# A change to a kernel

A Trainium2 kernel in raw Bass. Each change is traced through the code before it is run; then its result is given, and at the end why.

## The inputs

The reference program's inputs, by name, type and shape:

~~~text
x: float32 [4, 512, 128]
ctx_1024: float32 [4, 77, 128]
L0_ffn_gate_w: float32 [128, 8]
L0_ffn_bias: float32 [8]
L0_ffn_up_w: float32 [8, 128, 512]
L0_ffn_up_b: float32 [8, 512]
L0_ffn_down_w: float32 [8, 512, 128]
L0_ffn_down_b: float32 [8, 128]
L0_ffn_sw_up: float32 [128, 512]
L0_ffn_sb_up: float32 [512]
L0_ffn_sw_down: float32 [512, 128]
L0_ffn_sb_down: float32 [128]
~~~

## The kernel

This version passes the check below. Parts that the changes do not touch are left out, as marked.

~~~python
from contextlib import ExitStack
import concourse.bass as bass
from concourse import mybir
F32 = mybir.dt.float32
F16 = mybir.dt.float16
BF16 = mybir.dt.bfloat16
U32 = mybir.dt.uint32
ALU = mybir.AluOpType
ACT = mybir.ActivationFunctionType
AX_X = mybir.AxisListType.X
P = 128
B, S, H = 4, 512, 128
SMALL = 77
TILES = B * S // P
TPB = S // P
BLOCKS = 16
W = S // BLOCKS
STEPS = SMALL + BLOCKS - 1
LANES = B * BLOCKS
DIST_BOUNDS = 0, 4, 16, 40, STEPS
PAIRS = 2 * (W + 1)
SHIP_BOUNDS = 0, 40, 62, 86, STEPS
PER = 3
QS = -(-(SMALL + 1) // PER)
ABOVE = PER * QS - SMALL
GROUP = 32
READ_BOUNDS = 0, *((s - BLOCKS + ABOVE + 1) // PER for s in SHIP_BOUNDS[2:-1]), QS
LOW = 4 * S
LAG = 14
TERMS = 3
PAD = BLOCKS - 1
PITCH = B * S
DRAM_ROWS = SMALL + 2 * PAD + (B - 1) * BLOCKS
CHOICE_PITCH = 2 * PITCH
D_PIECES = 11
BIG = 1e30
EPS = 1e-5
E, TOP = 8, 2
I = 4 * H
NCH = I // P
SLOTS = 2
Y_SLOTS = 4
HALVES = 2
ET = 2 * P
PARTS = ET // P
TILES_EACH = B * S // ET
CAPACITY = B * S + ET
PAD_ROW = E * CAPACITY
POOL_PATH = B - 1
ROW_HOMES = 6
ROUTED = (0, TPB), (TPB, TILES)
EXPERT_TILES = (TOP * B * S + E * (ET - 1)) // ET
WSCALE = 256.0
OUT_SCALE = 0.1
def build(nc, x, ctx_in, gate_w, gate_b, up_w, up_b, down_w, down_b, sw_up, sb_up, sw_down, sb_down, out):
    with ExitStack() as stack:
        def sb(name, shape, dt=F32):
            return stack.enter_context(nc.sbuf_tensor(name, shape, dt))
        def sem(name):
            return stack.enter_context(nc.semaphore(name))
        banks = [stack.enter_context(nc.psum_tensor(f"bank{i}", [P, 512], F32)) for i in range(8)]
        arena_a = sb("arena_a", [P, STEPS * (W + 1)])
        arena_b = sb("arena_b", [P, max((STEPS + 1) * (W + 1), (B - 1) * NCH * S // 2)])
        arena_c = sb("arena_c", [P, STEPS * (W + 1)])
        arena_d = sb("arena_d", [P, STEPS * PAIRS])
        dsk = arena_a[0:LANES, :].rearrange("l (s w) -> l s w", w=W + 1)
        cost = arena_b[0:LANES, 0:(STEPS + 1) * (W + 1)].rearrange(
            "l (s w) -> l s w", w=W + 1)
        best = arena_c[0:LANES, :].rearrange("l (s w) -> l s w", w=W + 1)
        arena_f = sb("arena_f", [P, STEPS * PAIRS])
        arena_g = sb("arena_g", [P, (STEPS + 1) * PAIRS])
        choice = arena_f[0:LANES, 0:STEPS * W].bitcast(F16).rearrange("l (s a w) -> l s a w", a=2, w=W)
        goes_left, goes_diag = choice[:, :, 0, :], choice[:, :, 1, :]
        row_plane = arena_f[:, 3 * B * S // 2:3 * B * S // 2 + PER * S].bitcast(F16)
        row_choice = row_plane.rearrange("p (t k a c) -> p t k a c", t=PER, a=2, c=W)
        edge = sb("edge", [LANES, 2])
# ... lines 77 to 96 left out
        y2 = x_sb
        yT = arena_f[:, 0:B * S].rearrange("p (b s) -> p b s", s=S)
        ysqT = arena_f[:, B * S:2 * B * S].rearrange("p (b s) -> p b s", s=S)
        ctxm2T = sb("ctxm2T", [P, B, SMALL])
        ctxsq = sb("ctxsq", [SMALL, H])
# ... lines 102 to 107 left out
        def piece(n):
            return arena_d[:, n * I:(n + 1) * I] if n < D_PIECES else arena_g[:, (n - D_PIECES) * I:(n - D_PIECES + 1) * I]
        exits = arena_b[:, 0:PER * S].bitcast(F16).rearrange("p (k s) -> p k s", k=PER)
        def halves(arena, first, n=1):
            return arena[:, first * S // 2:(first + n) * S // 2].bitcast(F16)
# ... lines 113 to 128 left out
        up_hi = sb("up_hi", [P, (E + 1) * I], F16)
        up_lo = sb("up_lo", [P, (E + 1) * I], F16)
        down_hi = sb("down_hi", [P, (E + 1) * I], F16)
        down_lo = sb("down_lo", [P, (E + 1) * I], F16)
# ... lines 133 to 155 left out
        carry_on = [sb(f"carry_on{i}", [P, E, t1 - t0]) for i, (t0, t1) in enumerate(ROUTED)]
        first_row = sb("first_row", [P, len(ROUTED) + 1, E])
        thresholds = sb("thresholds", [P, E, TILES_EACH])
        tile_no = sb("tile_no", [P, EXPERT_TILES])
# ... lines 160 to 175 left out
        tile_expert = sb("tile_expert", [1, EXPERT_TILES], U32)
        yT_hi = arena_a[:, 0:TILES * P // 2].bitcast(F16)
        yT_lo = arena_a[:, TILES * P // 2:TILES * P].bitcast(F16)
        by_token = arena_b[:, 0:TILES * H], arena_c[:, 0:TILES * H]
        accT = arena_d[:, 0:B * S]
        bias_of_tile = arena_a[:, 0:TILES * H]
        def within(arena, start, shape, dt=F32):
            n = 1
            for m in shape:
                n *= m
            n = n // 2 if dt == F16 else n
            view = arena[:, start:start + n]
            view = view.bitcast(F16) if dt == F16 else view
            names = " ".join("abc"[:len(shape)])
            sizes = dict(zip("abc", shape))
            return view.rearrange(f"p ({names}) -> p {names}", **sizes), start + n
        x_flat = x_sb[:].rearrange("p n d -> p (n d)")
        result, at = within(x_flat, 0, (B, TPB, H))
        hid, at = within(arena_f, 0, (SLOTS, HALVES, I * PARTS // HALVES))
        hid_hi, at = within(arena_d, TILES * H, (SLOTS, HALVES, I * PARTS // HALVES), F16)
        shared_hi = [within(arena_b, b * NCH * S // 2, (NCH, S), F16)[0] for b in range(B - 1)]
        shared_hi.append(within(arena_f, 2 * B * S, (NCH, S), F16)[0])
        y_row, at = within(arena_d, at, (Y_SLOTS, PARTS, H))
        S_LAST = at
        xT, at = within(arena_a, TILES * P, (SLOTS, HALVES * ET), F16)
        x_row, at = within(arena_f, B * S, (ROW_HOMES, PARTS * (H + 2)))
        x_row = x_row.rearrange("p k (n d) -> p k n d", n=PARTS)
        hid_lo, at = within(arena_g, 0, (SLOTS, HALVES, I * PARTS // HALVES), F16)
        shared_g, at = within(arena_g, at, (2, S))
        shared_lo = []
        for b in range(B - 1):
            half, at = within(arena_g, at, (NCH, S), F16)
            shared_lo.append(half)
        shared_lo.append(within(arena_d, S_LAST, (NCH, S), F16)[0])
        row_and_place2, at = within(arena_c, 0, (TILES, H + 2))
        weight = row_and_place[:, :, H + 1], row_and_place2[:, :, H + 1]
        peak = sb("peak", [P, B, TPB])
        peak_eps = sb("peak_eps", [P, B, TPB])
        inv_peak = sb("inv_peak", [P, B, TPB])
        dist_dram = nc.dram_tensor("dist_dram", (DRAM_ROWS, PITCH), F32, kind="Internal")
        choice_dram = nc.dram_tensor("choice_dram", (DRAM_ROWS, CHOICE_PITCH), F16, kind="Internal")
        sorted_dram = nc.dram_tensor("sorted_dram", (PAD_ROW + ET, H + 2), F32, kind="Internal")
        expert_dram = nc.dram_tensor("expert_dram", (TOP * B * S, H), F32, kind="Internal")
# ... lines 219 to 241 left out
        dist_out = sem("dist_out")
        dsk_in = [sem(f"dsk_in{k}") for k in range(len(DIST_BOUNDS) - 1)]
        lanes_ready = sem("lanes_ready")
        inputs_ready = sem("inputs_ready")
# ... lines 246 to 313 left out
        path_by_pool = sem("path_by_pool")
        x_row_in = [sem(f"x_row_in{k}") for k in range(ROW_HOMES)]
        xT_in_psum = sem("xT_in_psum")
        xT_by_dve = sem("xT_by_dve")
# ... lines 318 to 323 left out
        y_row_ready = sem("y_row_ready")
        y_row_out = [sem(f"y_row_out{k}") for k in range(Y_SLOTS)]
        s_up_done = sem("s_up_done")
        s_gelu_done = sem("s_gelu_done")
        s_hi_ready = sem("s_hi_ready")
        s_hi_by_dve = sem("s_hi_by_dve")
        s_hid_ready = sem("s_hid_ready")
        s_down_done = sem("s_down_done")
        accT_ready = sem("accT_ready")
        total_in_psum = sem("total_in_psum")
        by_token_in = [sem(f"by_token_in{b}") for b in range(B)]
        tail = sem("tail")
        peak_ready = sem("peak_ready")
        result_ready = sem("result_ready")
        scaled_by_act = sem("scaled_by_act")
        out_done = sem("out_done")
        x_tiles = x.rearrange("b (n p) d -> b p n d", p=P)
        out_tiles = out.rearrange("b (n p) d -> b p n d", p=P)
        UP_BANK = 0
        XT_BANKS = 4, 7
        S_DOWN_BANKS = 2, 3
        S_UP_BANKS = 0, 1
        GATES_BANK = 4
        RANK_BANKS = 4, 5
        Y_BANKS = 5, 6
        SPLIT_BANKS = 5, 6
        WALK_BANK = 4
        TERM_BANKS = 7, 4
        BOUNDS_BANK = 7
        def batch_tiles(b):
            return slice(b * TPB, (b + 1) * TPB)
        def group_list(g):
            return list(range(g * TPB, (g + 1) * TPB))
        def skewed(dram, s0, s1):
            return bass.AP(tensor=dram, offset=(PAD + s0 - (BLOCKS - 1)) * PITCH + B * S - W,
                           ap=[[PITCH - W, LANES], [PITCH, s1 - s0], [1, W]])
        def matrix_rows(dram, r0, r1, b0=0, b1=B, c0=0, c1=S):
            return bass.AP(tensor=dram, offset=(PAD + r0 + BLOCKS * b0) * PITCH + (B - 1 - b0) * S + c0,
                           ap=[[PITCH, r1 - r0], [BLOCKS * PITCH - S, b1 - b0], [1, c1 - c0]])
        def tiles_of_yT(v, g):
            return v.rearrange("p (t c) -> p t c", c=P)[:, batch_tiles(g), :]
        def skewed_choice(s0, s1):
            return bass.AP(tensor=choice_dram, offset=(PAD + s0 - (BLOCKS - 1)) * CHOICE_PITCH + CHOICE_PITCH - 2 * W,
                           ap=[[CHOICE_PITCH - 2 * W, LANES], [CHOICE_PITCH, s1 - s0], [1, 2 * W]])
        def choice_rows(b, q0, q1):
            return bass.AP(tensor=choice_dram,
                           offset=(PAD + PER * q0 - ABOVE + BLOCKS * b) * CHOICE_PITCH + (B - 1 - b) * 2 * S,
                           ap=[[PER * CHOICE_PITCH, q1 - q0], [CHOICE_PITCH, PER], [1, 2 * S]])
        above_first = bass.AP(tensor=choice_dram, offset=(PAD - ABOVE) * CHOICE_PITCH + (B - 1) * 2 * S,
                              ap=[[BLOCKS * CHOICE_PITCH - 2 * S, B], [CHOICE_PITCH, ABOVE], [1, 2 * S]])
        def read_rows(engine, k, batches):
            q0, q1 = READ_BOUNDS[k - 1], READ_BOUNDS[k]
            for b in batches:
                engine.dma_start(row_plane[b * GROUP + q0:b * GROUP + q1, :].rearrange("q (t c) -> q t c", t=PER),
                                 choice_rows(b, q0, q1)).then_inc(rows_in, 16)
        def read_results(engine, k):
            for b in range(B):
                first = k * B * S + b * S
                engine.dma_start(by_token[k][:, b * S:(b + 1) * S].rearrange("p (n d) -> p n d", d=H),
                                 expert_dram.ap()[first:first + S, :].rearrange("(n p) d -> p n d", p=P)
                                 ).then_inc(by_token_in[b], 16)
        def cast_by_dve(n):
            return n >= 3 and n % 3 == 0
        def casts_by_act(n):
            return sum(not cast_by_dve(k) for k in range(n + 1))
        def summed(n):
            return banks[n // TPB][:, n % TPB * H:(n % TPB + 1) * H]
        def walk(engine, b, meet):
            at, kept, word = [slice(0, 1)], 0, slice(0, 1)
            for n in range(1, QS):
# ... lines 394 to 396 left out
                word = bass.ds(column, 1)
                at.append(bass.ds(column, 1))
                if n >= LAG:
                    if n == LAG:
# ... lines 401 to 409 left out
        def _(sp):
# ... lines 411 to 429 left out
            for e in range(E + 1):
                sp.dma_start(piece(2 * e), up_w[e] if e < E else sw_up).then_inc(stage_ld[e], 16)
                sp.dma_start(piece(2 * e + 1).rearrange("p (c d) -> p c d", d=H),
                             (down_w[e] if e < E else sw_down).rearrange("(c p) d -> p c d", p=P)
                             ).then_inc(stage_ld[e], 16)
            sp.wait_ge(rows_cleared, 1)
# ... lines 436 to 438 left out
            def ship(k):
                s0, s1 = SHIP_BOUNDS[k], SHIP_BOUNDS[k + 1]
                sp.wait_ge(compared, s1)
                sp.dma_start(skewed_choice(s0, s1), choice[:, s0:s1].rearrange("l s a w -> l s (a w)")
                             ).then_inc(choice_out[k], 16)
# ... lines 444 to 453 left out
            def load(j, k):
                first = sp.value_load(tile_row[0:1, j:j + 1], min_val=0, max_val=PAD_ROW)
                sp.dma_start(x_row[:, k], sorted_dram.ap()[bass.ds(first, ET), :].rearrange("(p n) d -> p n d", n=PARTS)
                             ).then_inc(x_row_in[k], 16)
            def pad(first):
                rows = sorted_dram.ap()[first, :].rearrange("(p n) d -> p n d", n=PARTS)
                sp.dma_start(rows, padding[:]).then_inc(pads_out, 16)
            sp.wait_ge(ffn_const_ready, 1)
            pad(slice(PAD_ROW, PAD_ROW + ET))
            for b in range(B):
                if b:
                    sp.wait_ge(row_lo_ready, b)
                else:
                    sp.wait_ge(row_lo_by_pool, 1)
                sp.dma_start(row_and_place2[:, batch_tiles(b), 0:H], row_and_place[:, batch_tiles(b), 0:H]
                             ).then_inc(second_in[b], 16)
            sp.wait_ge(ends_ready, 1)
            for e in range(E):
                pad(bass.ds(sp.value_load(end_row[0:1, e:e + 1], min_val=0, max_val=PAD_ROW - ET), ET))
            sp.wait_ge(table_ready, 2)
            sp.wait_ge(pads_out, 16 * (E + 1))
            sp.wait_ge(scattered, 16 * TOP * TILES)
            for j in range(EXPERT_TILES):
                if j >= ROW_HOMES:
                    done = j - ROW_HOMES
                    sp.wait_ge(y_row_out[done % Y_SLOTS], 16 * PARTS * (done // Y_SLOTS + 1))
                load(j, j % ROW_HOMES)
                if j == ROW_HOMES:
                    sp.wait_ge(bias_cleared, 1)
                if j >= ROW_HOMES and j < ROW_HOMES + TILES:
                    t = j - ROW_HOMES
                    sp.dma_start(bias_of_tile[t * E:(t + 1) * E, t * H:(t + 1) * H], down_b).then_inc(bias_in, 16)
            for k in range(Y_SLOTS):
                sp.wait_ge(y_row_out[k], 16 * PARTS * len(range(k, EXPERT_TILES, Y_SLOTS)))
            read_results(sp, 0)
            for b in range(B):
                sp.wait_ge(result_ready, b + 1)
                sp.dma_start(out_tiles[b], result[:, b, :, :]).then_inc(out_done, 16)
            sp.wait_ge(out_done, 16 * B)
        @block.gpsimd
        def _(pool):
            pool.memset(ident[:], 0.0).then_inc(pool_step, 1)
            pool.memset(ones[:], 1.0)
            pool.memset(eps[:], EPS)
            pool.wait_ge(pool_step, 1)
            pool.affine_select(out=ident[:], in_=ident[:], compare_op=ALU.not_equal, fill=1.0, base=0,
                               pattern=[[-1, P]], channel_multiplier=1).then_inc(const_ready, 1)
            pool.memset(big[:], BIG).then_inc(big_ready, 1)
            pool.memset(best[:, :, 0], BIG)
            pool.memset(cost[:, 0, :], BIG)
            pool.memset(ends[:], 0.0).then_inc(pool_step, 1)
            pool.wait_ge(pool_step, 2)
# ... lines 506 to 562 left out
            def meet(q, column):
                group = slice(GROUP, 2 * GROUP)
                return pool.tensor_copy(met_at[group, q, :].unsqueeze(2), exits[group, :, column])
# ... lines 566 to 569 left out
            pool.tensor_scalar(held[:, POOL_PATH], columns[0:SMALL], bounds[:, 0, POOL_PATH:POOL_PATH + 1],
                               bounds[:, 1, POOL_PATH:POOL_PATH + 1], ALU.max, ALU.min).then_inc(pool_held, 1)
            pool.wait_ge(pool_held, 1)
            pool.tensor_tensor(held[:, POOL_PATH], held[:, POOL_PATH], columns[0:SMALL], ALU.subtract).then_inc(pool_held, 1)
# ... lines 574 to 604 left out
        def _(act):
# ... lines 606 to 653 left out
            def keep(to, row, a, scale, done):
                act.activation(to.rearrange("p (k c) -> p k c", c=W), row_choice[:, row, :, a, :], ACT.Copy, scale=scale
                               ).then_inc(done, 1)
            act.wait_ge(rows_in, 16 * B * (len(READ_BOUNDS) - 1))
            keep(stays[0], 0, 0, 1.0, stays_ready)
            for row in range(1, PER):
                keep(lowered[row], row, 1, -LOW / 2, lowered_ready)
                keep(stays[row], row, 0, 1.0, stays_ready)
            def meet(q, column):
                group = slice(0, GROUP)
                return act.activation(met_at[group, q, :].unsqueeze(2), exits[group, :, column], ACT.Copy)
            act.wait_ge(whole_exits_ready, 1)
            walk(act, 0, meet).then_inc(walked_by_act, 1)
            def keep_sum(b):
                act.activation(x2[:, batch_tiles(b), :], banks[b][:].rearrange("p (n d) -> p n d", d=H), ACT.Copy
                               ).then_inc(x2_ready, 1)
            def deviation(g):
                t = batch_tiles(g)
                act.wait_ge(var2_ready, g + 1)
                act.activation(sd[:, t], mv[:, t, 1], ACT.Sqrt, bias=eps[:]).then_inc(sd2_ready, 1)
            def normalise(g):
                act.wait_ge(shift_ready, g + 1)
                for t in group_list(g):
                    act.activation(y2[:, t, :], summed(t), ACT.Identity, bias=shift[:, t:t + 1],
                                   scale=rstd[:, t:t + 1]).then_inc(y2_ready, 1)
            def turned_high(g):
                act.wait_ge(y2T_in_psum, g + 1)
                act.activation(tiles_of_yT(yT_hi, g), banks[4 + g][:].rearrange("p (b t) -> p b t", t=P),
                               ACT.Copy).then_inc(y2T_hi_ready, 1)
            def high_rows(g):
                act.wait_ge(y2_ready, TPB * (g + 1))
                act.activation(row_hi[:, batch_tiles(g)], y2[:, batch_tiles(g), :], ACT.Copy).then_inc(row_hi_ready, 1)
            def squash(i):
                t = slice(*ROUTED[i])
                act.wait_ge(logits_ready, i + 1)
                act.activation(score[:, t], logits[:, t], ACT.Sigmoid).then_inc(score_ready, 1)
# ... lines 690 to 698 left out
            turned_high(1)
            normalise(2)
            normalise(3)
            turned_high(2)
            turned_high(3)
            high_rows(1)
            squash(1)
            high_rows(2)
            high_rows(3)
            for b in range(B):
                keep_sum(b)
            def shared():
                def keep_down(b):
                    act.wait_ge(s_down_done, b + 1)
                    act.activation(accT[:, b * S:(b + 1) * S], banks[S_DOWN_BANKS[b % 2]][:], ACT.Identity,
                                   bias=shared_b[:]).then_inc(accT_ready, 1)
                for n in range(B * NCH):
                    act.wait_ge(s_up_done, n + 1)
                    b, c = n // NCH, n % NCH
                    if n >= 2:
                        act.wait_ge(s_hid_ready, n - 1)
                    act.activation(shared_g[:, n % 2, :], banks[S_UP_BANKS[n % 2]][:], ACT.Gelu,
                                   bias=up_bias[:, E, n % NCH:n % NCH + 1], scale=1.0 / WSCALE).then_inc(s_gelu_done, 1)
                    if not cast_by_dve(n):
                        act.wait_ge(s_gelu_done, n + 1)
                        act.activation(shared_hi[b][:, c, :], shared_g[:, n % 2, :], ACT.Copy).then_inc(s_hi_ready, 1)
                    if n == NCH - 1:
                        act.wait_ge(gatesT_in_psum, 1)
                        act.activation(gatesT[:], banks[GATES_BANK][:, 0:TILES * E], ACT.Copy).then_inc(gatesT_ready, 1)
                    if n % NCH == NCH - 1 and n >= 3 * NCH - 1:
                        keep_down(n // NCH - 2)
                for b in range(B - 2, B):
                    keep_down(b)
            def keep_turned(j, k):
                act.wait_ge(xT_in_psum, j + 1)
                act.activation(xT[:, k, :], banks[XT_BANKS[k]][:], ACT.Copy).then_inc(xT_by_act, 1)
            def gelu(j, k):
                for m in range(HALVES):
                    act.wait_ge(up_done, j * HALVES + (m + 1))
                    for q in range(NCH // HALVES):
                        cols = slice(q * ET, (q + 1) * ET)
                        bias = tile_bias[:, j:j + 1, m * (NCH // HALVES) + q]
                        last = act.activation(hid[:, k, m, cols], banks[UP_BANK + HALVES * k + m][:, cols], ACT.Gelu,
                                              bias=bias, scale=1.0 / WSCALE)
                    last.then_inc(gelu_done, 1)
            def y_copy(j):
                act.wait_ge(y_done, j + 1)
                if j >= Y_SLOTS:
                    act.wait_ge(y_row_out[j % Y_SLOTS], j // Y_SLOTS * (16 * PARTS))
                for n in range(PARTS):
                    last = act.activation(y_row[:, j % Y_SLOTS, n], banks[Y_BANKS[j % SLOTS]][:, n * H:(n + 1) * H],
                                          ACT.Copy, scale=x_row[:, j % ROW_HOMES, n, H + 1:H + 2])
                last.then_inc(y_row_ready, 1)
            shared()
            keep_turned(1, 1)
            act.wait_ge(tile_bias_ready, NCH)
            for j in range(EXPERT_TILES + SLOTS):
                if j >= SLOTS:
                    y_copy(j - SLOTS)
                if j < EXPERT_TILES:
                    gelu(j, j % SLOTS)
                if j + SLOTS < EXPERT_TILES and j % 2:
                    keep_turned(j + SLOTS, j % SLOTS)
            for k in range(Y_SLOTS):
                act.wait_ge(y_row_out[k], 16 * PARTS * len(range(k, EXPERT_TILES, Y_SLOTS)))
            read_results(act, 1)
            for b in range(B):
# ... lines 766 to 770 left out
        def _(pe):
# ... lines 772 to 817 left out
            def meet(q, column):
                return pe.matmul(banks[WALK_BANK][:, q * PER:(q + 1) * PER], minus_one[:], exits[:, :, column],
                                 start=True, stop=True)
# ... lines 821 to 832 left out
            def add_rows(g):
                if g == POOL_PATH:
                    pe.wait_ge(path_by_pool, 1)
                else:
                    pe.wait_ge(on_path_ready, g + 1)
                for n in range(TPB):
                    for k in reversed(range(TERMS)):
                        mm = pe.matmul(summed(g * TPB + n), on_path[:, g, n * P:(n + 1) * P], ctx_terms[:, k, g, :],
                                       start=False, stop=n == TPB - 1 and k == 0)
                mm.then_inc(added_in_psum, 1)
            def turn_batch(g):
                for b, t in enumerate(group_list(g)):
                    pe.wait_ge(y2_ready, t + 1)
                    mm = pe.transpose(banks[4 + g][:, b * P:(b + 1) * P], y2[:, t, :], ident[:])
                mm.then_inc(y2T_in_psum, 1)
            def ask_gate(g):
                pe.wait_ge(y2T_lo_ready, g + 1)
                for n, t in enumerate(group_list(g)):
                    cols = slice(t * P, (t + 1) * P)
                    o = banks[4 + g][:, n * E:(n + 1) * E]
                    pe.matmul(o, yT_hi[:, cols], gate_hi[:], start=True, stop=False)
                    pe.matmul(o, yT_hi[:, cols], gate_lo[:], start=False, stop=False)
                    mm = pe.matmul(o, yT_lo[:, cols], gate_hi[:], start=False, stop=True)
                mm.then_inc(logits_in_psum, 1)
            def count_rows(i):
                t0, t1 = ROUTED[i]
                n = E * (t1 - t0)
                pe.wait_ge(picked_ready, i + 1)
                chosen = picked[:, t0:t1].rearrange("p n e -> p e n")
                o = banks[RANK_BANKS[i]]
                pe.matmul(o[:, 0:n], not_earlier[:], chosen, start=True, stop=True)
                pe.matmul(o[:, n:2 * n], ones16[:], chosen, start=True, stop=True).then_inc(ranks_in_psum, 1)
            for g in range(B):
                add_rows(g)
            pe.wait_ge(weights_ready, 1)
            turn_batch(0)
            ask_gate(0)
            turn_batch(1)
            count_rows(0)
            turn_batch(2)
            ask_gate(1)
            turn_batch(3)
            ask_gate(2)
            ask_gate(3)
            pe.wait_ge(halves_lo, 2 * (E + 1))
            def three_passes(o, a_hi, a_lo, b_hi, b_lo, start, stop):
                pe.matmul(o, a_hi, b_hi, start=start, stop=False)
                pe.matmul(o, a_hi, b_lo, start=False, stop=False)
                return pe.matmul(o, a_lo, b_hi, start=False, stop=stop)
            def shared_up(b, c):
                n = b * NCH + c
                if n < 2:
                    pe.wait_ge(x2_ready, n + 1)
                else:
                    pe.wait_ge(s_gelu_done, n - 1)
                w = slice(E * I + c * P, E * I + (c + 1) * P)
                t = slice(b * S, (b + 1) * S)
                three_passes(banks[S_UP_BANKS[n % 2]][:], up_hi[:, w], up_lo[:, w], yT_hi[:, t], yT_lo[:, t],
                             True, True).then_inc(s_up_done, 1)
            def shared_down(b):
                pe.wait_ge(s_hid_ready, (b + 1) * NCH)
                pe.wait_ge(x2_ready, B)
                if b >= 2:
                    pe.wait_ge(accT_ready, b - 1)
                o = banks[S_DOWN_BANKS[b % 2]][:]
                for c in range(NCH):
                    w = slice(E * I + c * P, E * I + (c + 1) * P)
                    mm = three_passes(o, down_hi[:, w], down_lo[:, w], shared_hi[b][:, c, :], shared_lo[b][:, c, :],
                                      c == 0, c == NCH - 1)
                mm.then_inc(s_down_done, 1)
            def shared():
                for b in range(B + 2):
                    if b < B:
                        for c in range(NCH):
                            shared_up(b, c)
                            if b == 0 and c == 1:
                                count_rows(1)
                    if b == 0:
                        pe.wait_ge(gates_ready, 1)
# ... lines 912 to 916 left out
            def turn(j, k):
                home = j % ROW_HOMES
                pe.wait_ge(x_row_in[home], (j // ROW_HOMES + 1) * 16)
                for half in range(HALVES):
                    for n in range(PARTS):
                        mm = pe.matmul(banks[XT_BANKS[k]][:, half * ET + n * P:half * ET + (n + 1) * P],
                                       x_row[:, home, n, half * H // 2:(half + 1) * H // 2].bitcast(F16), ident16[:],
                                       start=True, stop=True)
                mm.then_inc(xT_in_psum, 1)
            def up(j, k):
                pe.reg_load(expert_reg[k], tile_expert[0:1, j:j + 1])
                e = pe.snap(expert_reg[k], min_val=0, max_val=E - 1)
                pe.wait_ge(xT_by_act if j % 2 else xT_by_dve, j // 2 + 1)
                for m in range(HALVES):
                    for q in range(NCH // HALVES):
                        c = m * (NCH // HALVES) + q
                        o = banks[UP_BANK + HALVES * k + m][:, q * ET:(q + 1) * ET]
                        w = bass.ds(e * I + c * P, P)
                        mm = three_passes(o, up_hi[:, w], up_lo[:, w], xT[:, k, 0:ET], xT[:, k, ET:2 * ET], True, True)
                    mm.then_inc(up_done, 1)
            def down(j, k):
                e = pe.snap(expert_reg[k], min_val=0, max_val=E - 1)
                pe.wait_ge(hid_ready, j * HALVES + HALVES)
                for n in range(PARTS):
                    for c in range(NCH):
                        w = bass.ds(e * I + c * P, P)
                        m, q = c // (NCH // HALVES), c % (NCH // HALVES)
                        h = slice(q * ET + n * P, q * ET + (n + 1) * P)
                        mm = three_passes(banks[Y_BANKS[k]][:, n * H:(n + 1) * H], hid_hi[:, k, m, h], hid_lo[:, k, m, h],
                                          down_hi[:, w], down_lo[:, w], c == 0, c == NCH - 1)
                mm.then_inc(y_done, 1)
# ... lines 948 to 972 left out
        def _(dve):
            def norm_stats(src, tiles, done, stats_sem, var_sem):
                for n in tiles:
                    ins = dve.bn_stats(stats[:, n, :], src(n))
                ins.then_inc(stats_sem, 1)
                dve.wait_ge(stats_sem, done + 1)
                for n in tiles:
                    ins = dve.bn_aggr(mv[:, n, :], stats[:, n, :])
                ins.then_inc(var_sem, 1)
            def norm_apply(src, b, sd_sem, rstd_sem, y_sem):
                t = batch_tiles(b)
                dve.wait_ge(sd_sem, b + 1)
                dve.reciprocal(rstd[:, t], sd[:, t]).then_inc(rstd_sem, 1)
                dve.wait_ge(rstd_sem, b + 1)
                for n in range(b * TPB, (b + 1) * TPB):
                    ins = dve.tensor_scalar(y[:, n, :], src[:, n, :], mv[:, n, 0:1], rstd[:, n:n + 1],
                                            ALU.subtract, ALU.mult)
                    if y_sem is y_ready:
                        ins.then_inc(y_sem, 1)
                if y_sem is not y_ready:
                    ins.then_inc(y_sem, 1)
# ... lines 994 to 1004 left out
            dve.wait_ge(pads_ready, 1)
            dve.tensor_reduce(end_lane[:], ends[:], AX_X, ALU.max).then_inc(lanes_ready, 1)
            dve.wait_ge(lanes_ready, 1)
            dve.tensor_scalar(dsk[:, :, 0], best[:, :, 0], end_lane[:, 0:1], None, ALU.mult).then_inc(lanes_ready, 1)
# ... lines 1009 to 1012 left out
            for s in range(STEPS):
# ... lines 1014 to 1024 left out
                dve.tensor_tensor_scan(cost[:, s + 1, :], best[:, s, :], dsk[:, s, :], edge[:, s % 2:s % 2 + 1],
                                       ALU.min, ALU.add).then_inc(cost_ready, 1)
                dve.tensor_tensor(goes_diag[:, s], cost[:, s, 0:W], cost[:, s, 1:W + 1], ALU.is_le)
            dve.wait_ge(cost_ready, STEPS)
            dve.tensor_tensor(goes_left[:, STEPS - 1], cost[:, STEPS, 0:W], best[:, STEPS - 1, 1:W + 1], ALU.is_lt
                              ).then_inc(compared, 1)
            def lift(row, src, to, done):
                dve.wait_ge(lowered_ready, row)
                dve.tensor_tensor(below, src, lowered[row], ALU.add).then_inc(table_step, 1)
                dve.wait_ge(table_step, done + 1)
                dve.tensor_tensor(below[:, 1:S], below[:, 1:S], src[:, 0:S - 1], ALU.max).then_inc(table_step, 1)
                dve.wait_ge(table_step, done + 2)
                dve.wait_ge(stays_ready, row + 1)
                return dve.tensor_tensor_scan(to, stays[row], below, 0.0, ALU.mult, ALU.min)
            def aim(row):
                return dve.tensor_tensor(targets[row].rearrange("p (k c) -> p k c", c=W),
                                         columns[:].rearrange("p (k c) -> p k c", c=W), row_choice[:, row, :, 1, :],
                                         ALU.subtract)
            def leave(row, to):
                return dve.tensor_tensor_scan(to, stays[row], targets[row], 0.0, ALU.mult, ALU.min)
            exit_of = [exits[:, k, 2 * S - 2::-2] for k in range(PER)]
            dve.wait_ge(walk_const_ready, 1)
            dve.wait_ge(compared, STEPS)
            dve.wait_ge(rows_in, 16 * B * (len(READ_BOUNDS) - 1))
            aim(0).then_inc(table_step, 1)
            dve.wait_ge(table_step, 1)
# ... lines 1051 to 1060 left out
            for n in range(1, QS):
# ... lines 1062 to 1073 left out
                if n == 8:
                    dve.wait_ge(table_step, 10)
                    dve.tensor_tensor(below[:, 1:S], below[:, 1:S], reach[2][:, 0:S - 1], ALU.max).then_inc(table_step, 1)
                if n == 10:
                    dve.wait_ge(table_step, 11)
# ... lines 1079 to 1086 left out
            def own(group):
                return own_q[group, 0, :].unsqueeze(1).to_broadcast([group.stop - group.start, PER, QS])
# ... lines 1089 to 1104 left out
            def hold(b):
                dve.tensor_scalar(held[:, b], columns[0:SMALL], bounds[:, 0, b:b + 1], bounds[:, 1, b:b + 1],
                                  ALU.max, ALU.min).then_inc(held_ready, 1)
            def trace(b):
                dve.wait_ge(held_ready, b + 1)
                dve.tensor_tensor(on_path[:, b], held[:, b], columns[0:SMALL], ALU.is_equal).then_inc(on_path_ready, 1)
            def first_stats(g):
                dve.wait_ge(added_in_psum, g + 1)
                for t in group_list(g)[:2]:
                    dve.bn_stats(stats[:, t, :], summed(t))
            def rest_stats(g):
                for t in group_list(g)[2:]:
                    ins = dve.bn_stats(stats[:, t, :], summed(t))
                ins.then_inc(stats2_ready, 1)
                dve.wait_ge(stats2_ready, g + 1)
                for t in group_list(g):
                    ins = dve.bn_aggr(mv[:, t, :], stats[:, t, :])
                ins.then_inc(var2_ready, 1)
            def low_rows(g):
                dve.wait_ge(row_hi_ready, g + 1)
                dve.tensor_tensor(row_lo[:, batch_tiles(g)], y2[:, batch_tiles(g), :], row_hi[:, batch_tiles(g)],
                                  ALU.subtract).then_inc(row_lo_ready, 1)
            def spread(g):
                t = batch_tiles(g)
                dve.wait_ge(sd2_ready, g + 1)
                dve.reciprocal(rstd[:, t], sd[:, t]).then_inc(rstd2_ready, 1)
                dve.wait_ge(rstd2_ready, g + 1)
                dve.scalar_tensor_tensor(shift[:, t], mv[:, t, 0], -1.0, rstd[:, t], ALU.mult, ALU.mult
                                         ).then_inc(shift_ready, 1)
            def turned_low(g):
                dve.wait_ge(y2T_hi_ready, g + 1)
                dve.tensor_tensor(tiles_of_yT(yT_lo, g), banks[4 + g][:].rearrange("p (b t) -> p b t", t=P),
                                  tiles_of_yT(yT_hi, g), ALU.subtract).then_inc(y2T_lo_ready, 1)
            def per_tile(v):
                return v.unsqueeze(2).to_broadcast([P, v.shape[1], E])
            def each_tile(v, n):
                return v.unsqueeze(2).to_broadcast([P, E, n])
            steps = [0]
            def routed(ins, meanwhile=None):
                steps[0] += 1
                ins.then_inc(route, 1)
                if meanwhile:
                    meanwhile()
                dve.wait_ge(route, steps[0])
            def flat(v):
                return v.rearrange("p n e -> p (n e)")
            def keep_logits(g):
                t = batch_tiles(g)
                dve.wait_ge(logits_in_psum, g + 1)
                return dve.scalar_tensor_tensor(
                    logits[:, t], banks[4 + g][:, 0:TPB * E].rearrange("p (n e) -> p n e", e=E), 1.0 / WSCALE,
                    gate_b_sb[:].unsqueeze(1).to_broadcast([P, TPB, E]), ALU.mult, ALU.add)
            def choose(i):
                t = slice(*ROUTED[i])
                dve.wait_ge(score_ready, i + 1)
                for k, sc in enumerate((score, score2)):
                    routed(dve.tensor_reduce(top[:, k, t], sc[:, t], AX_X, ALU.max))
                    routed(dve.tensor_tensor(is_top[:, t], sc[:, t], per_tile(top[:, k, t]), ALU.is_equal))
                    routed(dve.tensor_tensor_scan(flat(met[:, t]), flat(same_token[:, t]), flat(is_top[:, t]), 0.0,
                                                  ALU.mult, ALU.add))
                    routed(dve.scalar_tensor_tensor(pick[:, k, t], met[:, t], 1.0, is_top[:, t], ALU.is_equal, ALU.mult))
                    if k == 0:
                        routed(dve.scalar_tensor_tensor(score2[:, t], pick[:, 0, t], -4.0, score[:, t],
                                                        ALU.mult, ALU.add))
                dve.tensor_tensor(picked[:, t], pick[:, 0, t], pick[:, 1, t], ALU.add).then_inc(picked_ready, 1)
                routed(dve.scalar_tensor_tensor(denom[:, t], top[:, 0, t], 1e-6, top[:, 1, t], ALU.add, ALU.add))
                routed(dve.reciprocal(denom[:, t], denom[:, t]))
                for k in range(TOP):
                    dve.tensor_tensor(weight[k][:, t], top[:, k, t], denom[:, t], ALU.mult)
            def place_rows(i):
                t0, t1 = ROUTED[i]
                t, n = slice(t0, t1), t1 - t0
                o = banks[RANK_BANKS[i]]
                dve.wait_ge(ranks_in_psum, i + 1)
                routed(dve.tensor_tensor_scan(running[i][:].rearrange("p e n -> p (e n)"),
                                              carry_on[i][:].rearrange("p e n -> p (e n)"),
                                              o[:, E * n:2 * E * n], 0.0, ALU.mult, ALU.add))
                routed(dve.tensor_tensor(offset[i][:], o[:, 0:E * n].rearrange("p (e n) -> p e n", e=E), running[i][:],
                                         ALU.add),
                       lambda: dve.tensor_tensor(first_row[:, i + 1], first_row[:, i], running[i][:, :, n - 1], ALU.add
                                                 ).then_inc(aside_ready, 1))
                routed(dve.tensor_tensor(place[:, t].rearrange("p n e -> p e n"), each_tile(first_row[:, i], n),
                                         offset[i][:], ALU.add))
                routed(dve.tensor_tensor(part[:, 0, t], pick[:, 0, t], place[:, t], ALU.mult),
                       lambda: dve.tensor_tensor(part[:, 1, t], pick[:, 1, t], place[:, t], ALU.mult
                                                 ).then_inc(aside_ready, 1))
                with nc.allow_low_precision(reason="one whole number and zeros"):
                    for k in range(TOP):
                        if k:
                            dve.wait_ge(aside_ready, 2 * (i + 1))
                        dve.tensor_reduce(slot[:, k, t], part[:, k, t], AX_X, ALU.add).then_inc(slots_ready, 1)
# ... lines 1196 to 1200 left out
            trace(2)
            first_stats(0)
            rest_stats(0)
            first_stats(1)
            spread(0)
            rest_stats(1)
            first_stats(2)
            spread(1)
            rest_stats(2)
            turned_low(0)
            spread(2)
            first_stats(3)
            keep_logits(0).then_inc(logits_ready, 1)
            rest_stats(3)
            choose(0)
            place_rows(0)
            spread(3)
            for g in range(1, B):
                turned_low(g)
                ins = keep_logits(g)
            ins.then_inc(logits_ready, 1)
            choose(1)
            place_rows(1)
            low_rows(1)
            dve.tensor_copy(end_row[:], first_row[0:1, len(ROUTED)]).then_inc(ends_ready, 1)
            low_rows(2)
            low_rows(3)
            def shared_half(n):
                b, c = n // NCH, n % NCH
                if cast_by_dve(n):
                    dve.wait_ge(s_gelu_done, n + 1)
                    dve.tensor_copy(shared_hi[b][:, c, :], shared_g[:, n % 2, :]).then_inc(s_hi_by_dve, 1)
                    dve.wait_ge(s_hi_by_dve, n // 3)
                else:
                    dve.wait_ge(s_hi_ready, casts_by_act(n))
                dve.tensor_tensor(shared_lo[b][:, c, :], shared_g[:, n % 2, :], shared_hi[b][:, c, :], ALU.subtract
                                  ).then_inc(s_hid_ready, 1)
            def every_tile(v):
                return v.unsqueeze(1).to_broadcast([P, EXPERT_TILES, E])
            tile_nos = tile_no[:].unsqueeze(2).to_broadcast([P, EXPERT_TILES, E])
            dve.wait_ge(slots_ready, TOP * len(ROUTED))
            shared_half(0)
            shared_half(1)
            for k in range(TOP):
                routed(dve.scalar_tensor_tensor(part[:, k], pick[:, k], WSCALE, per_tile(weight[k]),
                                                ALU.mult, ALU.mult))
            dve.tensor_tensor(gates[:], part[:, 0], part[:, 1], ALU.add).then_inc(gates_ready, 1)
            shared_half(2)
            routed(dve.tensor_tensor(exceeds[:], each_tile(first_row[:, len(ROUTED)], TILES_EACH), thresholds[:],
                                     ALU.is_gt), lambda: shared_half(3))
            routed(dve.tensor_reduce(tiles_of[:], exceeds[:], AX_X, ALU.add), lambda: shared_half(4))
# ... lines 1252 to 1260 left out
            routed(dve.tensor_reduce(tile_row_f[:], skipped[:], AX_X, ALU.add),
                   lambda: dve.tensor_scalar(tile_expert[:], tile_expert_f[:], float(E - 1), None, ALU.min
                                             ).then_inc(table_ready, 1))
            routed(dve.scalar_tensor_tensor(tile_row_f[:], tile_no[0:1], float(ET), tile_row_f[:], ALU.mult, ALU.add),
                   lambda: shared_half(9))
            dve.tensor_scalar(tile_row[:], tile_row_f[:], float(PAD_ROW), None, ALU.min).then_inc(table_ready, 1)
            shared_half(10)
            routed(dve.tensor_tensor(started[:], every_tile(tiles_before[:]), tile_nos, ALU.is_le),
# ... lines 1269 to 1278 left out
            def keep_turned(j, k):
                dve.wait_ge(xT_in_psum, j + 1)
                dve.tensor_copy(xT[:, k, :], banks[XT_BANKS[k]][:]).then_inc(xT_by_dve, 1)
            def hid_halves(j, k):
                for m in range(HALVES):
                    dve.wait_ge(gelu_done, j * HALVES + (m + 1))
                    dve.tensor_copy(hid_hi[:, k, m, :], hid[:, k, m, :]).then_inc(hid_hi_ready, 1)
                    dve.wait_ge(hid_hi_ready, j * HALVES + (m + 1))
                    dve.tensor_tensor(hid_lo[:, k, m, :], hid[:, k, m, :], hid_hi[:, k, m, :], ALU.subtract
                                      ).then_inc(hid_ready, 1)
# ... lines 1289 to 1294 left out
            def find_peak(b):
                dve.wait_ge(total_in_psum, b + 1)
                dve.tensor_reduce(peak[:, b, :], banks[b][:].rearrange("p (n d) -> p n d", d=H), AX_X, ALU.max,
                                  apply_absolute_value=True).then_inc(peak_ready, 1)
                dve.wait_ge(peak_ready, b + 1)
                dve.tensor_scalar(peak_eps[:, b, :], peak[:, b, :], 1e-6 * WSCALE / OUT_SCALE, None, ALU.add
                                  ).then_inc(tail, 1)
                dve.wait_ge(tail, 2 * b + 1)
                dve.reciprocal(inv_peak[:, b, :], peak_eps[:, b, :]).then_inc(tail, 1)
            def add_x2(b):
                dve.wait_ge(scaled_by_act, b + 1)
                dve.tensor_tensor(result[:, b], result[:, b], x2[:, batch_tiles(b), :], ALU.add).then_inc(result_ready, 1)
# ... lines 1307 to 1311 left out
_INS = ["x", "ctx_1024"] + ["L0_ffn_" + n for n in ("gate_w", "bias", "up_w", "up_b", "down_w", "down_b",
                                                   "sw_up", "sb_up", "sw_down", "sb_down")]
def kernel(**inputs):
# ... lines 1315 to 1319 left out
    for name in _INS:
        a = np.ascontiguousarray(inputs[name])
        arrays[f"in_{name}"] = a
        args.append(nc.dram_tensor(f"in_{name}", a.shape, mybir.dt.from_np(a.dtype), kind="ExternalInput").ap())
    args.append(nc.dram_tensor("out_0", (B, S, H), F32, kind="ExternalOutput").ap())
# ... lines 1325 to 1328 left out
~~~

## The check

Each version is built for the chip and then run in the instruction-level simulator with its race detector on. The run must end, and the outputs must be finite and agree with the reference within bounds. A version can fail by a data race, a semaphore race, a deadlock, NaN or inf, wrong values, a read of memory that it has not written, or a refusal by the build. The simulator fills memory that was never written with NaN and refuses most reads of bytes that still belong to an earlier tile.

## Change 1, to the kernel above

~~~diff
--- before.py
+++ after.py
@@ -47,7 +47,7 @@
 CAPACITY = B * S + ET
 PAD_ROW = E * CAPACITY
 POOL_PATH = B - 1
-ROW_HOMES = 6
+ROW_HOMES = 10
 ROUTED = (0, TPB), (TPB, TILES)
 EXPERT_TILES = (TOP * B * S + E * (ET - 1)) // ET
 WSCALE = 256.0
@@ -194,7 +194,7 @@
         hid, at = within(arena_f, 0, (SLOTS, HALVES, I * PARTS // HALVES))
         hid_hi, at = within(arena_d, TILES * H, (SLOTS, HALVES, I * PARTS // HALVES), F16)
         shared_hi = [within(arena_b, b * NCH * S // 2, (NCH, S), F16)[0] for b in range(B - 1)]
-        shared_hi.append(within(arena_f, 2 * B * S, (NCH, S), F16)[0])
+        shared_hi.append(within(arena_f, STEPS * PAIRS - NCH * S // 2, (NCH, S), F16)[0])
         y_row, at = within(arena_d, at, (Y_SLOTS, PARTS, H))
         S_LAST = at
         xT, at = within(arena_a, TILES * P, (SLOTS, HALVES * ET), F16)
@@ -342,7 +342,7 @@
         UP_BANK = 0
         XT_BANKS = 4, 7
         S_DOWN_BANKS = 2, 3
-        S_UP_BANKS = 0, 1
+        S_UP_BANKS = 0, 1, 6, 7
         GATES_BANK = 4
         RANK_BANKS = 4, 5
         Y_BANKS = 5, 6
@@ -717,7 +717,7 @@
                     b, c = n // NCH, n % NCH
                     if n >= 2:
                         act.wait_ge(s_hid_ready, n - 1)
-                    act.activation(shared_g[:, n % 2, :], banks[S_UP_BANKS[n % 2]][:], ACT.Gelu,
+                    act.activation(shared_g[:, n % 2, :], banks[S_UP_BANKS[n % len(S_UP_BANKS)]][:], ACT.Gelu,
                                    bias=up_bias[:, E, n % NCH:n % NCH + 1], scale=1.0 / WSCALE).then_inc(s_gelu_done, 1)
                     if not cast_by_dve(n):
                         act.wait_ge(s_gelu_done, n + 1)
@@ -883,11 +883,11 @@
                 n = b * NCH + c
                 if n < 2:
                     pe.wait_ge(x2_ready, n + 1)
-                else:
-                    pe.wait_ge(s_gelu_done, n - 1)
+                elif n >= len(S_UP_BANKS):
+                    pe.wait_ge(s_gelu_done, n - len(S_UP_BANKS) + 1)
                 w = slice(E * I + c * P, E * I + (c + 1) * P)
                 t = slice(b * S, (b + 1) * S)
-                three_passes(banks[S_UP_BANKS[n % 2]][:], up_hi[:, w], up_lo[:, w], yT_hi[:, t], yT_lo[:, t],
+                three_passes(banks[S_UP_BANKS[n % len(S_UP_BANKS)]][:], up_hi[:, w], up_lo[:, w], yT_hi[:, t], yT_lo[:, t],
                              True, True).then_inc(s_up_done, 1)
             def shared_down(b):
                 pe.wait_ge(s_hid_ready, (b + 1) * NCH)
@@ -1219,9 +1219,9 @@
                 turned_low(g)
                 ins = keep_logits(g)
             ins.then_inc(logits_ready, 1)
+            low_rows(1)
             choose(1)
             place_rows(1)
-            low_rows(1)
             dve.tensor_copy(end_row[:], first_row[0:1, len(ROUTED)]).then_inc(ends_ready, 1)
             low_rows(2)
             low_rows(3)
~~~

### Trace

1. The hunks in order.
- `ROW_HOMES` 6 to 10: shape of `x_row` in `arena_f`, the `x_row_in` semaphores, the SP load loop, `turn`, `y_copy`.
- `shared_hi[3]`: moved within `arena_f` to `STEPS * PAIRS - NCH * S // 2`.
- `S_UP_BANKS` 2 to 4 entries: PSUM banks 6 and 7 join 0 and 1.
- ACT gelu in `shared`: bank index modulo 4; `shared_g` stays modulo 2.
- PE `shared_up`: bank modulo 4, wait on `s_gelu_done` loosened to match.
- DVE: `low_rows(1)` moves ahead of `choose(1)`.

2. Does the larger `x_row` fit `arena_f`? STEPS = 77 + 15 = 92, PAIRS = 66, so the arena has 6072 words. `hid` takes 2·2·512 = 2048, words 0 to 2048. `x_row` starts at B·S = 2048 and takes 10·2·130 = 2600, ending at 4648. The old `shared_hi[3]` at 4096 to 5120 would have overlapped it; the new one lies at 6072 − 1024 = 5048 up to 6072. These two are disjoint and in bounds. `row_plane` covers 3072 to 4608, but ACT's `keep` and DVE's `aim` read it in the path phase, upstream of the sort that precedes any `x_row` load. Other views of `arena_f` may sit in the left-out lines 113 to 128; nothing printed shows a clash.

3. Are the `x_row` homes reused safely? On SP, j = 0 to 9 load freely. At j = 10, `done` = 0 and SP waits for `y_row_out[0]` at 32. At j = 11, `done` = 1 waits for `y_row_out[1]` at 32. At j = 22, `done` = 12 waits for `y_row_out[0]` at 32·4 = 128. Tile `done` is the previous user of home j % 10, and its `y_row` goes out after `y_copy` has read the home's scale column, which follows `turn` and `down`. `turn` waits `x_row_in[home]` at (j // 10 + 1)·16: tile 10 waits 32, tile 22 waits 48 on home 2, whose loads are 2, 12, 22. The counts agree.

4. What else in SP's loop depends on `ROW_HOMES`? The same loop loads the bias:
`if j >= ROW_HOMES and j < ROW_HOMES + TILES:` with `t = j - ROW_HOMES`.
TILES = 16. The loop bound is `EXPERT_TILES = (TOP * B * S + E * (ET - 1)) // ET` = (4096 + 8·255) // 256 = 6136 // 256 = 23, so j runs 0 to 22.
With 6 homes the condition holds for j = 6 to 21: t = 0 to 15, sixteen DMAs, `bias_in` reaching 256. With 10 homes it would need j = 10 to 25, but j stops at 22. First trip j = 10, t = 0; middle j = 16, t = 6; last j = 22, t = 12. Only 13 DMAs are issued, so `bias_in` ends at 13·16 = 208. Rows 104 to 127 of `bias_of_tile`, for tiles 13, 14 and 15, never get `down_b`.

5. Is there another issue of the missing three? SP's text after the loop is printed: waits on `y_row_out`, `read_results(sp, 0)`, then `result_ready`. No bias DMA follows. The hunk does not touch any other site, and `t` is bounded by `EXPERT_TILES`.

6. What does the consumer do? The wait on `bias_in` is in left-out lines. What is printed: `gatesT` has TILES·E = 128 columns from `GATES_BANK`, and `bias_of_tile` has a block of E partitions per tile, filled by 16 separate DMAs. The Trainium skill's DMA page says that DMAs finish independently and only the full increment means all the data landed; a reader of all 128 rows therefore needs 16·16 = 256 on the one semaphore. The passing version supplied exactly 256. A wait for 256 now stalls at 208 for ever. The final sum feeds `find_peak`, which waits `total_in_psum`, and SP's last loop waits `result_ready`, so the stall would hold the whole end of the kernel. Were the unseen wait for exactly 208, the result would lack the bias for tiles 13 to 15 instead.

7. Bank 6 and 7 at first use: does `shared_up` n = 2 overwrite logits still being read? `keep_logits(2)` and `keep_logits(3)` read banks 6 and 7. PE issues `count_rows(1)` after c = 1, and it waits `picked_ready` at 2. DVE raises that in `choose(1)`, after `score_ready` at 2, which ACT raises after `logits_ready` at 2, raised by the last `keep_logits`. DVE is a strict FIFO and PE waits in program order, so `pe.wait_ge(picked_ready, i + 1)` closes this for n = 2 and 3.

8. Reuse across the four banks: n = 4 goes to bank 0 and waits `s_gelu_done` at 1, that is gelu 0. n = 9, bank 1, waits 6, that is gelu 5. n = 15, bank 7, waits 12, gelu 11. Each is the previous user of the bank. n = 0 and 1 still wait for `x2_ready` 1 and 2, and banks 2 and 3 are not used here. Afterwards `turn` writes bank 7 and `down` bank 6; `shared_down(3)` waits `s_hid_ready` at 16, hence gelu 14 and 15 are read out. The PE order of the first `turn` is partly left out, so this holds if `turn` follows `shared()`.

9. `shared_g` keeps two slots: gelu n waits `s_hid_ready` at n − 1, so the halves of n − 2 are finished. The ACT index change does not touch it.

10. Can the earlier `low_rows(1)` close a cycle? It waits `row_hi_ready` at 2. ACT gives that in `high_rows(1)`, after `turned_high(3)`, which needs `y2T_in_psum` at 4, from PE's `turn_batch(3)`. That needs `normalise(3)`, hence `spread(3)`, already issued on DVE. PE's `count_rows(0)` in between needs `choose(0)`, also earlier. `squash(1)` comes after `high_rows(1)` but does not wait for `row_lo`. No cycle appears, and SP's count for b = 1 is unchanged.

11. Weighing: the bank, slot and order changes hold on the printed lines. The certain fault is the bias loop, short by three DMAs because 10 + 16 exceeds 23. Its semaphore stops at 208 out of the 256 that sixteen loads gave. The forecast is a hang at the bias wait near the end; wrong values come second, only if the unseen wait asks for less.

Verdict before the run: it deadlocks (chance of passing: 3 in 100).

### Result

The version deadlocked.

~~~text
DeadlockException: Deadlock detected!
simulate(): machine quiescent with 64 timeline(s) still parked — deadlock:
  core 0 I-2285: parked on SemWait { wait: SyncWait { sync_type: semaphore, id: 251, ant_name: Some("tail"), wait_mode: sem_ge_imm, wait_value: Some(2), wait_reg: None }, receive_overhead_ns: 8 }
  core 0 I-5693: parked on SemWait { wait: SyncWait { sync_type: semaphore, id: 200, ant_name: Some("bias_in"), wait_mode: sem_ge_imm, wait_value: Some(256), wait_reg: None }, receive_overhead_ns: 29 }
[cut]
~~~

## Trying a fix

Steps 4 and 6 found this fault. The message, cut after two lines, shows `bias_in` awaited at 256 by I-5693; thirteen loads give 208. I-2285, waiting for `tail` at 2, is likely held behind it. The repair must issue t = 13 to 15 after `bias_cleared`.

~~~diff
--- before.py
+++ after.py
@@ -481,6 +481,6 @@
                 if j == ROW_HOMES:
                     sp.wait_ge(bias_cleared, 1)
-                if j >= ROW_HOMES and j < ROW_HOMES + TILES:
-                    t = j - ROW_HOMES
+                last_t = TILES if j == EXPERT_TILES - 1 else min(j - ROW_HOMES + 1, TILES)
+                for t in range(max(j - ROW_HOMES, 0), last_t if j >= ROW_HOMES else 0):
                     sp.dma_start(bias_of_tile[t * E:(t + 1) * E, t * H:(t + 1) * H], down_b).then_inc(bias_in, 16)
             for k in range(Y_SLOTS):
~~~

For j = 10 to 21 the loop issues t = 0 to 11, and j = 22 issues t = 12 to 15, so `bias_in` reaches 256. Every load still follows the wait for `bias_cleared`, and none waits for a tile beyond `done` = 12. The blocks are disjoint and no space is added. The remaining risk is a fault hidden by the hang, in the left-out views of `arena_f` or the final sum; that weighs little. Chance of passing: 87 in 100.

The patched version passed the check.

The run confirms that sixteen loads let the kernel end with right values; that the wait on `tail` was held behind them was a likely reading of left-out lines, which the pass supports. The patch, not run on a chip, cures the fault and keeps every hunk. It gives up the even spread of one load a trip: four fall on j = 22. Two loads a trip from j = 10 would also fit.

## Why change 1 failed

The deciding rule is arithmetic from the code: work issued one piece a trip, from an offset inside a loop, is complete only if offset plus count does not exceed the number of trips. Before the change 6 + 16 = 22 did not exceed 23. A chip would hang too (not run): the Trainium skill's page on debugging hangs lists unsatisfiable semaphore waits as a cause.

The trace in hindsight. The forecast was right. Step 4 decided it, and its recount agrees. Step 6 rested on a left-out wait and inferred "needs 16·16 = 256 on the one semaphore"; the message settles that doubt and removes its alternative of a lower wait with wrong values. Step 2 left unseen views of `arena_f` open, and step 8 the unseen order of the first `turn`. The deadlock alone does not settle these; the patched version, which differs from the failing one only in the bias loop's lines, ran without a reported fault there in the simulator.

To carry over. When a constant that sets a buffer's depth is raised, look for other work issued in a loop at an offset by that constant, and check that the trips left after the offset still issue all of it. At one piece a trip, offset plus count must fit the trip count, here 10 + 16 against 23; with more pieces in a trip, as in the patch, fewer trips are enough.
